# A change to a kernel

A Trainium2 kernel in raw Bass. Each change is traced through the code before it is run; then its result is given, and at the end why.

## The inputs

From the reference program:

~~~python
kernel_name = 'mk_hybrid_d1_jaxref_r8_fa6fb5'
~~~

The reference program's inputs, by name, type and shape:

~~~text
L0_attn_a_x: float32 [32, 256, 128]
L0_attn_a_wq_w: float32 [128, 128]
L0_attn_a_wq_b: float32 [128]
L0_attn_a_wk_w: float32 [128, 128]
L0_attn_a_wk_b: float32 [128]
L0_attn_a_wv_w: float32 [128, 128]
L0_attn_a_wv_b: float32 [128]
L0_attn_a_wo_w: float32 [128, 128]
L0_attn_a_wo_b: float32 [128]
L0_attn_a_qn_w: float32 [8]
L0_attn_a_kn_w: float32 [8]
L0_attn_b_W_Q: float32 [128, 128]
L0_attn_b_W_K: float32 [128, 128]
L0_attn_b_W_V: float32 [128, 128]
L0_ffn_w_gate: float32 [352, 128]
L0_ffn_w_up: float32 [352, 128]
L0_ffn_w_down: float32 [128, 352]
~~~

## The kernel

This version passes the check below. Parts that the changes do not touch are left out, as marked.

~~~python
from contextlib import ExitStack
import concourse.bass as bass
from concourse import mybir
P = 128
QD = 32
LAG_A1, LAG_A2, LAG_F, LAG_B = 0, 1, (2, 4), 3
DEPTH = 6
X_RING, Y_RING, OUT_RING, V_RING = 6, 3, 3, 2
NEG = -1.0e30
LN_EPS = 1e-5
RMS_EPS = 1e-5
CLIP = 10000.0
# ... lines 13 to 27 left out
class Turn:
# ... lines 29 to 31 left out
        T = Turn(self.eng, self.t, self.seqs)
        T.by, T.counts = by, self.counts
        return T
    def seq(self, lag):
        return self.t - (lag + self.by)
    def on(self, lag):
        return not self.known or 0 <= self.seq(lag) < self.seqs
    def value(self, lag, per, at):
        lag += self.by
        if self.known:
            return per * min(self.t - lag, self.seqs - 1) + at if self.t - lag < self.seqs else per * self.seqs
        if per > 2:
            if per not in self.counts:
                self.counts[per] = self.eng.snap(self.t * per)
            return self.counts[per] + (at - per * lag)
        if (lag, per, at) not in self.counts:
            self.counts[lag, per, at] = self.eng.snap(self.t * per + (at - per * lag))
        return self.counts[lag, per, at]
    def wait(self, event, lag, per=1, at=None):
        n = self.value(lag, per, per if at is None else at)
        if not self.known or n > 0:
            self.eng.wait_ge(event, n)
def build(nc, x_dram, wq, bq, wk, bk, wv, bv, wo, bo, qn_w, kn_w, W_Q, W_K, W_V, w_gate, w_up, w_down, out_dram):
    SEQS, L, D = x_dram.shape
    TILES = L // P
    H, HD = D // qn_w.shape[0], qn_w.shape[0]
    FF = w_gate.shape[0]
    FC = -(-FF // P)
    FT = FF - (FC - 1) * P
    FB, XB = FF // FP4_BLOCK, D // FP4_BLOCK
    H4 = QD // HD
    G = H // H4
    NJ = P // QD
    WIN = 2 * QD
    NP = L // (2 * QD)
    VW = HD + 1
    HP = H // 2
    NW = L // QD
    A_SCALE = float(HD) ** -0.5 / ROOT_LIFT ** 2
    B_SCALE = float(D) ** -0.5
    TURNS = SEQS + DEPTH
    assert TILES == 2 and D == P and H4 * G * HD == D
    x_v = x_dram.rearrange("s (i p) d -> s p i d", p=P)
    out_v = out_dram.rearrange("s (i p) d -> s p i d", p=P)
    with ExitStack() as ctx:
        def sb(name, shape, dt=F32):
            return ctx.enter_context(nc.sbuf_tensor(name, shape, dt))
        def bank(name, dt=F32):
            return ctx.enter_context(nc.psum_tensor(name, [P, 512 if dt == F32 else 1024], dt))
        def sem(name):
            return ctx.enter_context(nc.semaphore(name))
        w_raw = sb("w_raw", [P, 4, D])
        wb_raw = sb("wb_raw", [P, 2, D])
        w_v_b = sb("w_v_b", [P, D])
        ffn_raw = sb("ffn_raw", [P, 2 * FC * P + FF])
        ffn_r = sb("ffn_r", [P, 2 * FC * P + FF])
        ffn_q = sb("ffn_q", [P, 2 * FC * P + FF])
        WCOLS = 2 * FC * P + FF
        w_amax = sb("w_amax", [P, WCOLS // FP4_BLOCK])
        w_neg = sb("w_neg", [P, WCOLS // FP4_BLOCK])
        w_inv = sb("w_inv", [P, WCOLS // FP4_BLOCK])
        w_lift = sb("w_lift", [P, WCOLS], BF16)
        wqk_t = sb("wqk_t", [P, 2 * D])
        wv_t = sb("wv_t", [P, D])
        wo_t = sb("wo_t", [P, D])
        wb_t = sb("wb_t", [P, 2 * D])
        wqk_b = sb("wqk_b", [P, D])
        wgu_t = sb("wgu_t", [P, 2, FF])
        wd_t = sb("wd_t", [P, FC, D])
        w_z = sb("w_z", [P, 3, D])
        bias = sb("bias", [P, D])
        norm_w = sb("norm_w", [P, 2, HD])
        w_qk = sb("w_qk", [P, HD])
        w_diag = sb("w_diag", [P, D])
        k_mask = sb("k_mask", [P, H4])
        ident = sb("ident", [P, P])
        identb = sb("identb", [P, P], BF16)
# ... lines 109 to 121 stand in the diff
        qk_sq = sb("qk_sq", [P, TILES, 2, D])
        NR = 2 * TILES * H
        ms, ms_x = sb("ms", [P, NR]), sb("ms_x", [P, NR])
        rs_y = sb("rs_y", [P, 3, NR])
        rs_a = sb("rs_a", [P, NR])
        rs_b = sb("rs_b", [P, NR])
        rs_c = sb("rs_c", [P, NR])
        qk_n = sb("qk_n", [P, TILES, 2, D])
        v_s = sb("v_s", [P, TILES, D])
        v_win = sb("v_win", [P, V_RING, NW, 2, VW, HP])
        q_t = sb("q_t", [P, L])
        k_st = sb("k_st", [P, H4, QD + L])
        mx = sb("mx", [P, TILES, G * NJ])
        mx1 = sb("mx1", [P, TILES, G * NJ], BF16)
        mx2 = sb("mx2", [P, TILES, G * NJ], BF16)
        probs = sb("probs", [P, TILES, 2, 512])
        probs_t = sb("probs_t", [P, TILES, 2, 512])
        o_rs = sb("o_rs", [P, TILES * H])
        o_n = sb("o_n", [P, TILES * H, HD])
        o_bad = sb("o_bad", [P, TILES * H * HD], U8)
        o_t = sb("o_t", [P, L])
# ... lines 143 to 151 stand in the diff
        f_xu = sb("f_xu", [P, 2, TILES * D])
        f_xr = sb("f_xr", [P, 2, TILES * D])
        f_xq = sb("f_xq", [P, 2, TILES, D])
        f_xt = sb("f_xt", [P, 2, TILES, P])
        x_amax = sb("x_amax", [P, 2, TILES * XB])
        x_inv = sb("x_inv", [P, 2, TILES * XB])
        x_short = sb("x_short", [P, 2, TILES * XB])
        f_tanh = sb("f_tanh", [P, 2, TILES, FF])
        f_g = sb("f_g", [P, 2, TILES, FF])
        f_h = sb("f_h", [P, 2, TILES, FF])
        f_hs = sb("f_hs", [P, 2, TILES * FF])
        f_hlift = sb("f_hlift", [P, 2, TILES * FF], BF16)
        f_hu = sb("f_hu", [P, 2, TILES * FF])
        f_hr = sb("f_hr", [P, 2, TILES * FF])
        f_hq = sb("f_hq", [P, 2, TILES, FC * P])
        f_ht = sb("f_ht", [P, 2, TILES, FC, P])
# ... lines 168 to 176 stand in the diff
        b_nm = sb("b_nm", [P, TILES])
        b_p = sb("b_p", [P, 3 * P])
        b_pt = sb("b_pt", [P, 3 * P])
        b_sum = sb("b_sum", [P, TILES])
        b_rs = sb("b_rs", [P, TILES])
        ps_s = [bank("ps_s0"), bank("ps_s1")]
        ps_pt = bank("ps_pt")
        ps_a = bank("ps_a")
        ps_m = bank("ps_m")
        ps_g = bank("ps_g")
        ps_u = bank("ps_u")
# ... lines 188 to 203 stand in the diff
        w_centred, w_ps, w_evac, bw_ps, bw_evac = (sem(n) for n in ("w_centred", "w_ps", "w_evac", "bw_ps", "bw_evac"))
        k_mask_made, ffn_scale, ffn_step = (sem(n) for n in ("k_mask_made", "ffn_scale", "ffn_step"))
        ffn_lift, ffn_ps, ffn_evac = (sem(n) for n in ("ffn_lift", "ffn_ps", "ffn_evac"))
        def all_turns(eng, turn):
            for t in range(-1, TURNS):
                turn(Turn(eng, t, SEQS))
        block = ctx.enter_context(nc.Block())
        V_PARTS = 16 * 2 * 2 * NJ
        N_ROWS, N_W, N_B, N_FFN = 16 * 3, 16 * 7, 16 * 3, 16 * (2 * FC + 1)
        @block.sync
        def _(sp):
            sp.dma_start(x_ln[:, 0], x_v[0]).then_inc(done["x_loaded_0"], 16)
            for i, w in enumerate((bq, bk, bv)):
                sp.dma_start(w_z[:, i, D - 1:D], bass.AP(w.tensor, w.offset, [[1, P], [1, 1]])).then_inc(w_loads, 16)
            rows = [(bias[:], bo), (norm_w[:, 0, :], qn_w), (norm_w[:, 1, :], kn_w)]
            for dst, w in rows:
                sp.dma_start(dst, bass.AP(w.tensor, w.offset, [[0, P], [1, w.shape[0]]])).then_inc(x0_rows, 16)
            for w, wd in enumerate((w_gate, w_up)):
                for c in range(FC):
                    n = P if c < FC - 1 else FT
                    sp.dma_start(ffn_raw[0:n, (w * FC + c) * P:(w * FC + c) * P + D],
                                 wd[c * P:c * P + n, :]).then_inc(ffn_loads, 16)
            sp.dma_start(ffn_raw[:, 2 * FC * P:], w_down).then_inc(ffn_loads, 16)
            for dst, w in [(wb_raw[:, 0, :], W_Q), (wb_raw[:, 1, :], W_K), (w_v_b[:], W_V)]:
                sp.dma_start(dst, w).then_inc(b_loads, 16)
            def load_x(T):
                if T.seq(LAG_A1) == 0:
                    return
                T.wait(done["y1"], LAG_A1 + X_RING)
                q = T.seq(LAG_A1)
                sp.dma_start(x_ln[:, q % X_RING], x_v[q]).then_inc(done[f"x_loaded_{q % X_RING}"], 16)
            def place_v(T):
                T.wait(done["v_evac"], LAG_A1)
                T.wait(done["pv"], LAG_A1 + V_RING, 2 * TILES)
                q = T.seq(LAG_A1)
                if q == 0:
                    sp.wait_ge(zeroed, 2)
                for e in range(2):
                    rows = v_win[WIN * e:WIN * e + WIN, q % V_RING, :, e, 0:HD, :].rearrange("p w d h -> p w (d h)")
                    for j in range(NJ):
                        own = v_s[QD * j:QD * j + QD, :, e * D // 2:e * D // 2 + D // 2]
                        sp.dma_start(rows[QD:, j::NJ], own).then_inc(done["v_placed"], 16)
                        n = TILES if j + 1 < NJ else TILES - 1
                        sp.dma_start(rows[0:QD, j + 1::NJ], own[:, 0:n]).then_inc(done["v_placed"], 16)
            def store(T):
                T.wait(done["y_out_1"], LAG_F[1], TILES)
                q = T.seq(LAG_F[1])
                sp.dma_start(out_v[q], y_out[:, q % OUT_RING]).then_inc(done[f"out_stored_{q % OUT_RING}"], 16)
            def turn(T):
                TL, T2 = T.later(-2), T.later(2)
                if TL.on(LAG_A1): load_x(TL)
                if T.on(LAG_A1): place_v(T)
                if T2.on(LAG_F[1]): store(T2)
            all_turns(sp, turn)
            for r in range(OUT_RING):
                sp.wait_ge(done[f"out_stored_{r}"], 16 * len(range(r, SEQS, OUT_RING)))
        @block.gpsimd
# ... lines 261 to 268 stand in the diff
                pool.affine_select(out=m[:], in_=m[:], compare_op=ALU.not_equal, fill=1.0, base=0,
                                   pattern=[[-1, P]], channel_multiplier=1).then_inc(ident_made, 1)
            pool.wait_ge(ident_made, 4)
            def window_masks(T):
                if T.seq(LAG_A1):
                    return
                pool.memset(win_mask[:], 0.0).then_inc(win_made, 1)
                for base, step, slope in ((-1, 1, -1), (QD, -1, 1)):
                    pool.wait_ge(win_made, 1 if base < 0 else 1 + H4)
                    for h in range(H4):
                        m = win_mask[QD * h:QD * h + QD]
                        pool.affine_select(out=m, in_=m, compare_op=ALU.is_ge, fill=NEG, base=base,
                                           pattern=[[0, 2], [step, WIN]], channel_multiplier=slope).then_inc(win_made, 1)
                pool.wait_ge(win_made, 1 + 2 * H4)
                pool.memset(win_mask[:, 0, 0:QD], NEG).then_inc(win_made, 1)
            def triangle_mask(T):
                if T.seq(LAG_A1):
                    return
                pool.memset(tri_mask[:], 0.0).then_inc(tri_made, 1)
                pool.wait_ge(tri_made, 1)
                pool.affine_select(out=tri_mask[:], in_=tri_mask[:], compare_op=ALU.is_ge, fill=NEG, base=0,
                                   pattern=[[-1, P]], channel_multiplier=1).then_inc(tri_made, 1)
            def head_weights(T):
                if T.seq(LAG_A1):
                    return
                pool.wait_ge(x0_rows, N_ROWS)
                pool.tensor_tensor(w_qk[:], norm_w[:, 0], norm_w[:, 1], ALU.mult).then_inc(k_mask_made, 1)
            def weights_scaled(T):
                if T.seq(LAG_A1):
                    return
                pool.wait_ge(ffn_scale, 3)
                pool.tensor_tensor(ffn_q[:].rearrange("p (b k) -> p b k", k=FP4_BLOCK),
                                   ffn_raw[:].rearrange("p (b k) -> p b k", k=FP4_BLOCK),
                                   w_amax[:].unsqueeze(2).to_broadcast([P, WCOLS // FP4_BLOCK, FP4_BLOCK]), ALU.mult
                                   ).then_inc(ffn_step, 1)
            def weights_quantised(T):
                if T.seq(LAG_A1):
                    return
                pool.wait_ge(ffn_step, 3)
                pool.tensor_tensor(ffn_q[:].rearrange("p (b k) -> p b k", k=FP4_BLOCK),
# ... lines 309 to 329 stand in the diff
                    pool.wait_ge(x0_rows, N_ROWS)
                x = x_ln[:, T.seq(LAG_A1) % X_RING]
                pool.tensor_tensor(x, x, bias[:].unsqueeze(1).to_broadcast([P, TILES, D]), ALU.add).then_inc(done["x_biased"], 1)
            def x_scaled(T, c):
                T.wait(done[f"x_inv_{c}"], LAG_F[c])
                T.wait(done[f"f_xr_{c}"], LAG_F[c] + 1)
                pool.tensor_tensor(f_xs[:, c].rearrange("p i (b k) -> p (i b) k", k=FP4_BLOCK),
                                   f_xn[:, c].rearrange("p i (b k) -> p (i b) k", k=FP4_BLOCK),
                                   x_inv[:, c].unsqueeze(2).to_broadcast([P, TILES * XB, FP4_BLOCK]),
                                   ALU.mult).then_inc(done[f"f_xs_{c}"], 1)
            def x_quantised(T, c):
                T.wait(done[f"f_xr_{c}"], LAG_F[c])
                T.wait(done[f"f_xt_ps_{c}"], LAG_F[c] + 1)
                pool.tensor_tensor(f_xq[:, c].rearrange("p i (b k) -> p (i b) k", k=FP4_BLOCK),
                                   f_xr[:, c].rearrange("p (b k) -> p b k", k=FP4_BLOCK),
                                   x_short[:, c].unsqueeze(2).to_broadcast([P, TILES * XB, FP4_BLOCK]),
                                   ALU.mult).then_inc(done[f"f_xq_{c}"], 1)
            def h_scaled(T, c):
                T.wait(done[f"h_inv_{c}"], LAG_F[c])
                T.wait(done[f"f_hr_{c}"], LAG_F[c] + 1)
                pool.tensor_tensor(f_hs[:, c].rearrange("p (b k) -> p b k", k=FP4_BLOCK),
                                   f_h[:, c].rearrange("p i (b k) -> p (i b) k", k=FP4_BLOCK),
                                   h_inv[:, c].unsqueeze(2).to_broadcast([P, TILES * FB, FP4_BLOCK]),
                                   ALU.mult).then_inc(done[f"f_hs_{c}"], 1)
            def h_quantised(T, c, i):
                T.wait(done[f"f_hr_{c}"], LAG_F[c])
                T.wait(done[f"f_ht_ps_{c}"], LAG_F[c] + 1, TILES, i + 1)
                pool.tensor_tensor(f_hq[:, c, i, 0:FF].rearrange("p (b k) -> p b k", k=FP4_BLOCK),
                                   f_hr[:, c, i * FF:i * FF + FF].rearrange("p (b k) -> p b k", k=FP4_BLOCK),
                                   h_short[:, c, i * FB:i * FB + FB].unsqueeze(2).to_broadcast([P, FB, FP4_BLOCK]),
                                   ALU.mult).then_inc(done[f"f_hq_{c}"], 1)
            def qk_normed(T):
                T.wait(done["a1_vec"], LAG_A1, len(A1_STEPS), A1_STEPS.index("y2") + 1)
                T.wait(done["qk_t_ps"], LAG_A1 + 1)
                pool.tensor_tensor(qk_n[:].rearrange("p i a (h d) -> p (i a h) d", d=HD),
                                   qk_c[:].rearrange("p i a (h d) -> p (i a h) d", d=HD),
                                   rs_y[:, 2].unsqueeze(2).to_broadcast([P, NR, HD]), ALU.mult
                                   ).then_inc(done["qk_n"], 1)
            def turn(T):
                TE, T1, T2 = T.later(-1), T.later(1), T.later(2)
                if T1.on(LAG_A1): a_rstd_nb(T1)
                if T2.on(LAG_A1): x_biased(T2)
                if T1.on(LAG_A1): head_weights(T1)
                if T2.on(LAG_A1): weights_scaled(T2)
                if T2.on(LAG_F[0]): h_quantised(T2, 0, 0)
                if T2.on(LAG_F[0]): h_quantised(T2, 0, 1)
                if T2.on(LAG_A1): weights_quantised(T2)
                if T2.on(LAG_F[1]): h_scaled(T2, 1)
                if TE.on(LAG_A1): triangle_mask(TE)
                if T1.on(LAG_F[0]): f_rstd_nb(T1, 0)
                if T1.on(LAG_A1): window_masks(T1)
                if T1.on(LAG_F[0]): x_scaled(T1, 0)
# ... lines 382 to 392 left out
        def _(act):
# ... lines 394 to 450 left out
            def x_lift(T, c):
                T.wait(done[f"f_xs_{c}"], LAG_F[c])
                T.wait(done[f"f_xr_{c}"], LAG_F[c] + 1)
                act.activation(f_xlift[:, c], f_xs[:, c].rearrange("p i d -> p (i d)"), ACT.Abs,
                               scale=FP4_LIFT).then_inc(done[f"f_xlift_{c}"], 1)
            def x_t(T, c):
                T.wait(done[f"f_xt_ps_{c}"], LAG_F[c])
                T.wait(done[f"f_up_{c}"], LAG_F[c] + 1, TILES)
                copy(f_xt[:, c].rearrange("p i d -> p (i d)"), ps_u[:, 0:L]).then_inc(done[f"f_xt_{c}"], 1)
# ... lines 460 to 463 left out
            def normed(T, s, lag, x, rstd, nb, out, read):
                T.wait(done[s.format("nb")], lag)
                T.wait(done[read], lag + 1)
                for i in range(TILES):
                    z = act.activation(out[:, i], x[:, i], ACT.Identity, bias=nb[:, i:i + 1], scale=rstd[:, i:i + 1])
                z.then_inc(done[s.format("xn")], 1)
            def a_normed(T):
                normed(T, "a_{}", LAG_A1, x_ln[:, T.seq(LAG_A1) % X_RING], a_rstd, a_nb, a_xn, "a_xt_ps")
            def b_normed(T):
                normed(T, "b_{}", LAG_B, y_mid[:, T.seq(LAG_B) % Y_RING], b_rstd, b_nb, b_xn, "b_xt_ps")
            def f_normed(T, c):
                T.wait(done[f"f_vec_{c}"], LAG_F[c] + 1, len(F_STEPS), F_STEPS.index("x_amax") + 1)
                normed(T, "f_{}_%d" % c, LAG_F[c], y_in[:, c, T.seq(LAG_F[c]) % Y_RING], f_rstd[:, c], f_nb[:, c], f_xn[:, c], f"f_xs_{c}")
# ... lines 477 to 488 left out
            def a_x_transposed(T):
                T.wait(done["a_xt_ps"], LAG_A1)
                T.wait(done["v_ps"], LAG_A1 + 1)
                copy(a_xt[0:D - 1, QD:], ps_m[0:D - 1, 0:L]).then_inc(done["a_xt"], 1)
            def squares(T):
                T.wait(done["qk_clipped"], LAG_A1)
                T.wait(done["a1_vec"], LAG_A1 + 1, len(A1_STEPS), A1_STEPS.index("ms") + 1)
                act.activation(qk_sq[:].rearrange("p i a d -> p (i a d)"), qk_c[:].rearrange("p i a d -> p (i a d)"),
                               ACT.Square, scale=float(HD) ** -0.5).then_inc(done["qk_sq"], 1)
# ... lines 498 to 506 left out
            def b_x_transposed(T):
                T.wait(done["b_xt_ps"], LAG_B)
                T.wait(done["b_s_ps"], LAG_B + 1)
                copy(b_xt[:], ps_m[:, 0:L]).then_inc(done["b_xt"], 1)
            def b_tv_evac(T):
                T.wait(done["b_tv_ps"], LAG_B)
                T.wait(done["b_out"], LAG_B + 1)
                copy(b_tv[:], ps_m[:]).then_inc(done["b_tv"], 1)
            def b_exp(T):
                T.wait(done["b_vec"], LAG_B, len(B_STEPS), B_STEPS.index("nm") + 1)
                T.wait(done["b_pt_ps"], LAG_B + 1)
                T.wait(done["b_vec"], LAG_B + 1, len(B_STEPS))
                for i in range(TILES):
                    act.activation(b_p[:, i * P:i * P + P * (i + 1)], ps_m[:, i * P:i * P + P * (i + 1)], ACT.Exp,
                                   bias=b_nm[:, i:i + 1], accum_out=b_sum[:, i:i + 1]
                                   ).then_inc(done["b_p"], 1)
            def b_p_transposed(T):
                T.wait(done["b_pt_ps"], LAG_B)
                T.wait(done["b_out"], LAG_B + 1)
                copy(b_pt[:], ps_m[:, 0:3 * P]).then_inc(done["b_pt"], 1)
            def turn(T):
                TE, T1, T2 = T.later(-1), T.later(1), T.later(2)
                if T2.on(LAG_F[0]): h_t(T2, 0, 0)
                if T2.on(LAG_F[1]): h_lift(T2, 1)
                if T2.on(LAG_A1): v_evac(T2)
                if T1.on(LAG_F[0]): f_normed(T1, 0)
                if T2.on(LAG_A1): weights_lift(T2)
                if T1.on(LAG_A1): weights_evac(T1)
                if T1.on(LAG_A1): a_x_transposed(T1)
                if T2.on(LAG_F[0]): h_t(T2, 0, 1)
                if T1.on(LAG_A2): exp(T1, 0, 0)
                if T1.on(LAG_A2): exp(T1, 0, 1)
                if T1.on(LAG_F[0]): x_lift(T1, 0)
                if T1.on(LAG_A1): squares(T1)
                if T1.on(LAG_A2): probs_t_evac(T1, 0, 0)
                if T2.on(LAG_A1): gate_up_evac(T2, 0)
                if T1.on(LAG_F[0]): x_t(T1, 0)
                if T2.on(LAG_F[1]): h_t(T2, 1, 0)
                if T1.on(LAG_F[1]): f_normed(T1, 1)
                if T2.on(LAG_A1): b_product_evac(T2)
                if T1.on(LAG_F[0]): tanh(T1, 0, 0)
                if T1.on(LAG_A2): probs_t_evac(T1, 0, 1)
                if T1.on(LAG_B): b_normed(T1)
                if T1.on(LAG_F[1]): x_lift(T1, 1)
                if T1.on(LAG_F[0]): tanh(T1, 0, 1)
                if T2.on(LAG_F[1]): h_t(T2, 1, 1)
                if T1.on(LAG_A2): exp(T1, 1, 0)
                if T1.on(LAG_B): b_x_transposed(T1)
                if T1.on(LAG_A2): exp(T1, 1, 1)
                if T1.on(LAG_A1): b_weights_evac(T1)
                if T1.on(LAG_F[1]): x_t(T1, 1)
                if T1.on(LAG_A2): probs_t_evac(T1, 1, 0)
                if T1.on(LAG_B): b_tv_evac(T1)
                if T1.on(LAG_F[1]): tanh(T1, 1, 0)
                if T1.on(LAG_F[0]): h_lift(T1, 0)
                if T1.on(LAG_A2): probs_t_evac(T1, 1, 1)
                if T1.on(LAG_F[1]): tanh(T1, 1, 1)
                if T1.on(LAG_B): b_exp(T1)
                if T.on(LAG_A2): q_transposed(T)
                if T.on(LAG_A2): k_stacked(T)
                if T1.on(LAG_A2): o_transposed(T1)
                if T2.on(LAG_A1): gate_up_evac(T2, 1)
                if T1.on(LAG_B): b_p_transposed(T1)
                if T2.on(LAG_A1): down_evac(T2)
                if T.on(LAG_A1): a_normed(T)
# ... lines 572 to 597 stand in the diff
                return dve.scalar_tensor_tensor(out, lift, FP4_HALVES, xs, ALU.max, ALU.add)
            def dropped(out, u, lift):
                return dve.scalar_tensor_tensor(out, lift, FP4_HALVES, u, ALU.max, ALU.subtract)
            dve.memset(zeros[:], 0.0)
            dve.memset(f_hq[:, :, :, FF:], 0.0)
            dve.memset(k_st[:, :, 0:QD], 0.0)
            dve.memset(a_xt[0:96, 0:QD], 0.0)
            dve.memset(a_xt[96:P], 1.0)
            dve.memset(wd_t[FT:P, FC - 1, :], 0.0)
            for w in range(2):
                dve.memset(ffn_raw[FT:P, ((w + 1) * FC - 1) * P:((w + 1) * FC - 1) * P + D], 0.0)
            dve.memset(v_win[:], 0.0).then_inc(zeroed, 1)
            dve.wait_ge(zeroed, 1)
            for j in range(2):
                z = dve.memset(v_win[WIN * j:WIN * j + WIN, :, :, j, HD], 1.0)
            z.then_inc(zeroed, 1)
            def weights_centred(T):
                if T.seq(LAG_A1):
                    return
                dve.wait_ge(w_loads, N_W)
                for i in range(3):
                    z = dve.tensor_scalar(w_z[:, i, 0:D - 1], w_raw[:, i, 0:D - 1], w_raw[:, i, D - 1:D], None, ALU.subtract)
                z.then_inc(w_centred, 1)
            def head_masks(T):
                if T.seq(LAG_A1):
                    return
                dve.wait_ge(ident_made, 4)
                dve.wait_ge(k_mask_made, 1)
                dve.scalar_tensor_tensor(w_diag[:].rearrange("p (h d) -> p h d", d=HD),
                                         ident[:].rearrange("p (h d) -> p h d", d=HD), A_SCALE,
                                         w_qk[:].unsqueeze(1).to_broadcast([P, H, HD]), ALU.mult, ALU.mult
                                         ).then_inc(k_mask_made, 1)
                dve.wait_ge(k_mask_made, 2)
                dve.tensor_reduce(k_mask[:], w_diag[:].rearrange("p (g s d) -> p s g d", g=G, s=H4), AXY, ALU.add
                                  ).then_inc(k_mask_made, 1)
            def weight_scales(T):
                if T.seq(LAG_A1):
                    return
                dve.wait_ge(ffn_loads, N_FFN)
                dve.tensor_reduce(w_amax[:], ffn_raw[:].rearrange("p (b k) -> p b k", k=FP4_BLOCK), AX, ALU.max,
                                  apply_absolute_value=True).then_inc(ffn_scale, 1)
                dve.wait_ge(ffn_scale, 1)
                dve.tensor_scalar(w_neg[:], w_amax[:], -1.0 / FP4_TOP, -FP4_LEAST, ALU.mult, ALU.min)
                dve.tensor_scalar(w_inv[:], w_amax[:], FP4_SHORT / FP4_TOP, FP4_LEAST, ALU.mult, ALU.max
                                  ).then_inc(ffn_scale, 1)
                dve.wait_ge(ffn_scale, 2)
                dve.reciprocal(w_amax[:], w_inv[:]).then_inc(ffn_scale, 1)
            def weights_up(T):
                if T.seq(LAG_A1):
                    return
                dve.wait_ge(ffn_lift, 1)
                lifted(ffn_r[:], ffn_q[:], w_lift[:]).then_inc(ffn_step, 1)
# ... lines 650 to 654 left out
            def a1_step(T, step):
                T.wait(done["a1_vec"], LAG_A1, len(A1_STEPS), A1_STEPS.index(step) + 1)
            def a2_step(T, step):
                T.wait(done["a2_vec"], LAG_A2, len(A2_STEPS), A2_STEPS.index(step) + 1)
# ... lines 659 to 666 left out
            def smax_part2(T, i):
                T.wait(done["mx1"], LAG_A2, TILES, i + 1)
                dve.tensor_tensor(mx2[:, i], mx[:, i], mx1[:, i], ALU.subtract).then_inc(done["mx2"], 1)
            def qk_clip(T):
                T.wait(done["qk_ps"], LAG_A1)
                T.wait(done["qk_n"], LAG_A1 + 1)
                dve.tensor_scalar(qk_c[:].rearrange("p i a d -> p (i a d)"), ps_m[:], -CLIP, CLIP, ALU.max, ALU.min
                                  ).then_inc(done["qk_clipped"], 1)
            def ms_sum(T):
                T.wait(done["qk_sq"], LAG_A1)
                dve.tensor_reduce(ms[:], qk_sq[:].rearrange("p i a (h d) -> p (i a h) d", d=HD), AX, ALU.add
                                  ).then_inc(done["a1_vec"], 1)
            def ms_eps(T):
                a1_step(T, "ms")
                dve.tensor_scalar(ms_x[:], ms[:], RMS_EPS, 2 * RMS_EPS, ALU.add, ALU.max).then_inc(done["a1_vec"], 1)
            def seed(T):
                a1_step(T, "x")
                dve.tensor_scalar(rs_y[:, 0].bitcast(I32), ms_x[:].bitcast(I32), -0.5, float(RSQRT_SEED), ALU.mult, ALU.add
                                  ).then_inc(done["a1_vec"], 1)
            def root_a(T, j):
                a1_step(T, f"y{j}")
                if j == 0:
                    T.wait(done["qk_n"], LAG_A1 + 1)
                dve.tensor_tensor(rs_a[:], rs_y[:, j], rs_y[:, j], ALU.mult).then_inc(done["a1_vec"], 1)
            def root_b(T, j):
                a1_step(T, f"a{j}")
                dve.scalar_tensor_tensor(rs_b[:], rs_a[:], (1.0, -0.5 / ROOT_LIFT ** 2)[j], ms_x[:], ALU.mult, ALU.mult
                                         ).then_inc(done["a1_vec"], 1)
            def root_c(T):
                a1_step(T, "b0")
                dve.scalar_tensor_tensor(rs_c[:], rs_b[:], -10.0 / 3.0, rs_b[:], ALU.add, ALU.mult
                                         ).then_inc(done["a1_vec"], 1)
            def root_y(T, j):
                a1_step(T, ("c0", "b1")[j])
                dve.scalar_tensor_tensor(rs_y[:, j + 1], (rs_c, rs_b)[j][:], (5.0, 1.5)[j], rs_y[:, j], ALU.add, ALU.mult
                                         ).then_inc(done["a1_vec"], 1)
            def x_max(T, c):
                T.wait(done[f"f_xn_{c}"], LAG_F[c])
                dve.tensor_reduce(x_amax[:, c], f_xn[:, c].rearrange("p i (b k) -> p (i b) k", k=FP4_BLOCK), AX, ALU.max,
                                  apply_absolute_value=True).then_inc(done[f"f_vec_{c}"], 1)
            def x_scales(T, c):
                f_step(T, c, "x_amax")
                T.wait(done[f"f_xq_{c}"], LAG_F[c] + 1)
                dve.tensor_scalar(x_short[:, c], x_amax[:, c], FP4_SHORT / FP4_TOP, FP4_LEAST, ALU.mult, ALU.max
                                  ).then_inc(done[f"f_vec_{c}"], 1)
            def x_inverse(T, c):
                f_step(T, c, "x_short")
                T.wait(done[f"f_xs_{c}"], LAG_F[c] + 1)
                dve.reciprocal(x_inv[:, c], x_short[:, c]).then_inc(done[f"x_inv_{c}"], 1)
            def h_max(T, c):
                T.wait(done[f"f_h_{c}"], LAG_F[c], TILES)
                dve.tensor_reduce(h_amax[:, c], f_h[:, c].rearrange("p i (b k) -> p (i b) k", k=FP4_BLOCK), AX, ALU.max,
                                  apply_absolute_value=True).then_inc(done[f"f_vec_{c}"], 1)
            def h_scales(T, c):
                f_step(T, c, "h_amax")
                T.wait(done[f"f_hq_{c}"], LAG_F[c] + 1, TILES)
                dve.tensor_scalar(h_short[:, c], h_amax[:, c], FP4_SHORT / FP4_TOP, FP4_LEAST, ALU.mult, ALU.max
                                  ).then_inc(done[f"f_vec_{c}"], 1)
            def h_inverse(T, c):
                f_step(T, c, "h_short")
                T.wait(done[f"f_hs_{c}"], LAG_F[c] + 1)
                dve.reciprocal(h_inv[:, c], h_short[:, c]).then_inc(done[f"h_inv_{c}"], 1)
            def x_up(T, c):
                T.wait(done[f"f_xlift_{c}"], LAG_F[c])
                lifted(f_xu[:, c], f_xs[:, c].rearrange("p i d -> p (i d)"), f_xlift[:, c]
                       ).then_inc(done[f"f_vec_{c}"], 1)
            def x_round(T, c):
                f_step(T, c, "x_up")
                T.wait(done[f"f_xq_{c}"], LAG_F[c] + 1)
                dropped(f_xr[:, c], f_xu[:, c], f_xlift[:, c]).then_inc(done[f"f_xr_{c}"], 1)
            def h_up(T, c):
                T.wait(done[f"f_hlift_{c}"], LAG_F[c])
                lifted(f_hu[:, c], f_hs[:, c], f_hlift[:, c]).then_inc(done[f"f_vec_{c}"], 1)
            def h_round(T, c):
                f_step(T, c, "h_up")
                T.wait(done[f"f_hq_{c}"], LAG_F[c] + 1, TILES)
                dropped(f_hr[:, c], f_hu[:, c], f_hlift[:, c]).then_inc(done[f"f_hr_{c}"], 1)
            def gate(T, c, i):
                T.wait(done[f"f_tanh_{c}"], LAG_F[c], TILES, i + 1)
                T.wait(done[f"f_h_{c}"], LAG_F[c] + 1, TILES, i + 1)
                dve.scalar_tensor_tensor(f_g[:, c, i], f_tanh[:, c, i], 1.0, ps_g[:, 0:FF], ALU.add, ALU.mult
                                         ).then_inc(done[f"f_g_{c}"], 1)
            def h(T, c, i):
# ... lines 750 to 752 left out
                dve.tensor_tensor(f_h[:, c, i], f_g[:, c, i], ps_u[:, 0:FF], ALU.mult).then_inc(done[f"f_h_{c}"], 1)
            def f_residual(T, c, i):
                T.wait(done[f"f_down_{c}"], LAG_F[c], TILES, i + 1)
                q = T.seq(LAG_F[c])
                if c == 0:
                    out = y_mid[:, q % Y_RING, i]
# ... lines 759 to 762 left out
                dve.tensor_tensor(out, ps_x[:, FC * P:FC * P + D], y_in[:, c, q % Y_RING, i], ALU.add
                                  ).then_inc(done[f"y_out_{c}"], 1)
            def b_max(T):
                T.wait(done["b_s_ps"], LAG_B)
                T.wait(done["b_p"], LAG_B + 1, TILES)
                for i in range(TILES):
                    z = dve.tensor_reduce(b_nm[:, i:i + 1], ps_m[:, i * P:i * P + P * (i + 1)], AX, ALU.max, negate=True)
                z.then_inc(done["b_vec"], 1)
            def b_sums(T):
                T.wait(done["b_p"], LAG_B, TILES)
                dve.reciprocal(b_rs[:], b_sum[:]).then_inc(done["b_vec"], 1)
            def b_residual(T):
                T.wait(done["b_out"], LAG_B)
                T.wait(done["b_vec"], LAG_B, len(B_STEPS))
                q = T.seq(LAG_B) % Y_RING
                for i in range(TILES):
                    dve.scalar_tensor_tensor(y_in[:, 1, q, i], ps_m[:, i * P:i * P + P], b_rs[:, i:i + 1],
                                             y_mid[:, q, i], ALU.mult, ALU.add).then_inc(done["y3"], 1)
# ... lines 781 to 783 left out
            def o_normed(T):
                a2_step(T, "o_rs")
                T.wait(done["o_t_ps"], LAG_A2 + 1)
                dve.tensor_tensor(o_n[:], view(ps_a[:], 0, (VW, TILES * H), (1, HD)),
                                  o_rs[:].unsqueeze(2).to_broadcast([P, TILES * H, HD]), ALU.mult
                                  ).then_inc(done["a2_vec"], 1)
            def o_bad_found(T):
                a2_step(T, "o_n")
                dve.tensor_scalar(o_bad[:], o_n[:].rearrange("p a d -> p (a d)"), 0.0, 0.0, ALU.mult, ALU.not_equal
# ... lines 793 to 796 left out
            def a_residual(T):
                T.wait(done["a_out"], LAG_A2)
                T.wait(done["x_biased"], LAG_A2)
                q = T.seq(LAG_A2)
                dve.tensor_tensor(y_in[:, 0, q % Y_RING], ps_a[:, 0:L].rearrange("p (i d) -> p i d", d=D),
                                  x_ln[:, q % X_RING], ALU.add).then_inc(done["y1"], 1)
            def turn(T):
# ... lines 804 to 806 left out
                if T1.on(LAG_A1): a_stats(T1)
# ... lines 808 to 810 left out
                if T2.on(LAG_F[0]): h_up(T2, 0)
# ... lines 812 to 824 left out
                if T1.on(LAG_F[0]): f_stats(T1, 0)
# ... lines 826 to 832 left out
                if T2.on(LAG_F[1]): h_up(T2, 1)
# ... lines 834 to 840 left out
                if T1.on(LAG_F[1]): f_stats(T1, 1)
                if T1.on(LAG_A1): qk_clip(T1)
                if T1.on(LAG_F[0]): x_up(T1, 0)
# ... lines 844 to 848 left out
                if T1.on(LAG_B): b_stats(T1)
# ... lines 850 to 862 left out
                if T1.on(LAG_F[1]): x_up(T1, 1)
# ... lines 864 to 874 left out
        def _(pe):
# ... lines 876 to 917 left out
            def qk_transpose(T):
                T.wait(done["qk_n"], LAG_A2)
                T.wait(done["f_g_0"], LAG_F[0] + 1, TILES)
                T.wait(done["f_g_1"], LAG_F[1] + 1, TILES)
                for a in range(2):
                    for i in range(TILES):
                        z = pe.transpose(ps_g[:, a * L + i * P:a * L + i * P + P], qk_n[:, i, a], ident[:])
# ... lines 925 to 965 left out
            def values(T, i, r):
                if i + r == 0:
                    T.wait(done["y1"], LAG_A2 + 1)
# ... lines 969 to 979 left out
            def bank_left(T, what, c, i):
                if i:
                    T.wait(done[f"{what}_{c}"], LAG_F[c], TILES, i)
# ... lines 983 to 988 left out
            def gate(T, c, i):
# ... lines 990 to 994 left out
                mm(ps_g[:, 0:FF], f_xt[:, c, i], wgu_t[:, 0]).then_inc(done[f"f_gate_{c}"], 1)
            def up(T, c, i):
# ... lines 997 to 999 left out
                mm(ps_u[:, 0:FF], f_xt[:, c, i], wgu_t[:, 1]).then_inc(done[f"f_up_{c}"], 1)
            def x_transpose(T, c):
# ... lines 1002 to 1005 left out
                for i in range(TILES):
                    z = pe.transpose(ps_u[:, i * P:i * P + P], f_xq[:, c, i], ident[:])
# ... lines 1008 to 1019 left out
            def a_x_transpose(T):
                T.wait(done["a_xn"], LAG_A1)
                T.wait(done["v_evac"], LAG_A1 + 1)
                for i in range(TILES):
                    z = pe.transpose(ps_m[:, i * P:i * P + P], a_xn[:, i], ident[:])
                z.then_inc(done["a_xt_ps"], 1)
            def qk(T):
                T.wait(done["a_xt"], LAG_A1)
# ... lines 1028 to 1030 left out
                for i in range(TILES):
                    z = mm(ps_m[:, i * L:i * L + L], a_xt[:, QD + i * P:QD + i * P + P], wqk_t[:])
                z.then_inc(done["qk_ps"], 1)
            def v(T):
                T.wait(done["qk_clipped"], LAG_A1)
                T.wait(done["y3"], LAG_B, TILES)
                for i in range(TILES):
                    z = mm(ps_m[:, i * P:i * P + P], a_xt[:, QD + i * P:QD + i * P + P], wv_t[:])
                z.then_inc(done["v_ps"], 1)
            def b_x_transpose(T):
                T.wait(done["b_xn"], LAG_B)
                T.wait(done["qk_clipped"], LAG_A1)
                T.wait(done["v_evac"], LAG_A1 + 1)
                T.wait(done["y3"], LAG_B + 1, TILES)
                for i in range(TILES):
                    z = pe.transpose(ps_m[:, i * P:i * P + P], b_xn[:, i], ident[:])
                z.then_inc(done["b_xt_ps"], 1)
            def b_left_and_v(T):
                T.wait(done["b_xt"], LAG_B)
                if T.seq(LAG_B) == 0:
                    pe.wait_ge(bw_evac, 2)
                mm(ps_m[:, 0:L], wqk_b[:], b_xt[:])
                for i in range(TILES):
                    z = mm(ps_m[:, L + i * P:L + i * P + P], b_xt[:, i * P:i * P + P], w_v_b[:])
                z.then_inc(done["b_tv_ps"], 1)
            def b_scores(T):
                T.wait(done["b_tv"], LAG_B)
# ... lines 1058 to 1060 left out
                mm(ps_m[:, 0:P], b_tv[:, 0:P], b_xt[:, 0:P], False, True)
                mm(ps_m[:, P:3 * P], b_tv[:, P:2 * P], b_xt[:], False, False)
                mm(ps_m[:, 2 * P:3 * P], identb[:], tri_mask[:], False, True).then_inc(done["b_s_ps"], 1)
            def b_p_transpose(T):
                T.wait(done["b_p"], LAG_B, TILES)
                for k in range(3):
                    z = pe.transpose(ps_m[:, k * P:k * P + P], b_p[:, k * P:k * P + P], ident[:])
                z.then_inc(done["b_pt_ps"], 1)
            def b_values(T):
                T.wait(done["b_pt"], LAG_B)
                mm(ps_m[:, 0:P], b_pt[:, 0:P], b_tv[:, L:L + P])
                mm(ps_m[:, P:2 * P], b_pt[:, P:2 * P], b_tv[:, L:L + P], True, False)
                mm(ps_m[:, P:2 * P], b_pt[:, 2 * P:3 * P], b_tv[:, L + P:], False, True).then_inc(done["b_out"], 1)
# ... lines 1074 to 1157 left out
~~~

## The check

Each version is built for the chip and then run in the instruction-level simulator with its race detector on. The run must end, and the outputs must be finite and agree with the reference within bounds. A version can fail by a data race, a semaphore race, a deadlock, NaN or inf, wrong values, a read of memory that it has not written, or a refusal by the build. The simulator fills memory that was never written with NaN and refuses most reads of bytes that still belong to an earlier tile.

## Change 1, to the kernel above

~~~diff
--- before.py
+++ after.py
@@ -109,13 +109,10 @@
         win_mask = sb("win_mask", [P, 2, WIN], BF16)
         tri_mask = sb("tri_mask", [P, P], BF16)
         minus_half = sb("minus_half", [P, TILES])
-        ln_eps = sb("ln_eps", [P, TILES])
-        ln_zero = sb("ln_zero", [P, TILES])
         zeros = sb("zeros", [P, L])
         x_ln = sb("x_ln", [P, X_RING, TILES, D])
-        a_bn = sb("a_bn", [P, TILES, 6])
-        a_mv = sb("a_mv", [P, TILES, 2])
-        a_ve, a_nm, a_rstd, a_nb = (sb(f"a_{n}", [P, TILES]) for n in ("ve", "nm", "rstd", "nb"))
+        a_bn = sb("a_bn", [P, TILES, 3])
+        a_ve, a_rstd, a_nb = (sb(f"a_{n}", [P, TILES]) for n in ("ve", "rstd", "nb"))
         a_xn = sb("a_xn", [P, TILES, D])
         a_xt = sb("a_xt", [P, QD + L])
         qk_c = sb("qk_c", [P, TILES, 2, D])
@@ -143,9 +140,8 @@
         y_in = sb("y_in", [P, 2, Y_RING, TILES, D])
         y_mid = sb("y_mid", [P, Y_RING, TILES, D])
         y_out = sb("y_out", [P, OUT_RING, TILES, D])
-        f_bn = sb("f_bn", [P, 2, TILES, 6])
-        f_mv = sb("f_mv", [P, 2, TILES, 2])
-        f_ve, f_nm, f_rstd, f_nb = (sb(f"f_{n}", [P, 2, TILES]) for n in ("ve", "nm", "rstd", "nb"))
+        f_bn = sb("f_bn", [P, 2, TILES, 3])
+        f_ve, f_rstd, f_nb = (sb(f"f_{n}", [P, 2, TILES]) for n in ("ve", "rstd", "nb"))
         f_xn = sb("f_xn", [P, 2, TILES, D])
         f_xs = sb("f_xs", [P, 2, TILES, D])
         f_xlift = sb("f_xlift", [P, 2, TILES * D], BF16)
@@ -168,9 +164,8 @@
         h_amax = sb("h_amax", [P, 2, TILES * FB])
         h_inv = sb("h_inv", [P, 2, TILES * FB])
         h_short = sb("h_short", [P, 2, TILES * FB])
-        b_bn = sb("b_bn", [P, TILES, 6])
-        b_mv = sb("b_mv", [P, TILES, 2])
-        b_ve, b_nmean, b_rstd, b_nb = (sb(f"b_{n}", [P, TILES]) for n in ("ve", "nmean", "rstd", "nb"))
+        b_bn = sb("b_bn", [P, TILES, 3])
+        b_ve, b_rstd, b_nb = (sb(f"b_{n}", [P, TILES]) for n in ("ve", "rstd", "nb"))
         b_xn = sb("b_xn", [P, TILES, D])
         b_xt = sb("b_xt", [P, L])
         b_tv = sb("b_tv", [P, 2 * L])
@@ -188,16 +183,16 @@
         ps_x = bank("ps_x")
         names = [f"x_loaded_{r}" for r in range(X_RING)] + [f"out_stored_{r}" for r in range(OUT_RING)]
         names += """
-            a_aggr x_biased a_ve a_rstd a_nb a_xn a_xt_ps a_xt qk_ps qk_clipped qk_sq a1_vec qk_n
+            a_stats x_biased a_ve a_rstd a_nb a_xn a_xt_ps a_xt qk_ps qk_clipped qk_sq a1_vec qk_n
             v_ps v_evac v_placed qk_t_ps q_t k_st s_half s_ps mx mx1 mx2 s_shift p pt_ps pt pv a2_vec o_t_ps o_t a_out y1
-            b_vec b_aggr b_ve b_rstd b_nb b_xn b_xt_ps b_xt b_tv_ps b_tv b_s_ps b_p b_pt_ps b_pt b_out y3""".split()
+            b_vec b_stats b_ve b_rstd b_nb b_xn b_xt_ps b_xt b_tv_ps b_tv b_s_ps b_p b_pt_ps b_pt b_out y3""".split()
         for c in range(2):
-            names += [f"{n}_{c}" for n in """f_vec f_aggr f_ve f_rstd f_nb f_xn x_inv f_xs f_xlift f_xr f_xq f_xt_ps f_xt
+            names += [f"{n}_{c}" for n in """f_vec f_stats f_ve f_rstd f_nb f_xn x_inv f_xs f_xlift f_xr f_xq f_xt_ps f_xt
                 h_inv f_hs f_hlift f_hr f_hq f_gate f_up f_tanh f_g f_h f_ht_ps f_ht f_down y_out""".split()]
-        A1_STEPS = "stats ms x y0 a0 b0 c0 y1 a1 b1 y2".split()
+        A1_STEPS = "ms x y0 a0 b0 c0 y1 a1 b1 y2".split()
         A2_STEPS = "o_rs o_n o_bad o_ok".split()
-        B_STEPS = "stats nm rs".split()
-        F_STEPS = "stats x_amax x_short x_up h_amax h_short h_up".split()
+        B_STEPS = "nm rs".split()
+        F_STEPS = "x_amax x_short x_up h_amax h_short h_up".split()
         done = {n: sem(n) for n in names}
         x0_rows, w_loads, b_loads, ffn_loads = (sem(n) for n in ("x0_rows", "w_loads", "b_loads", "ffn_loads"))
         zeroed, ident_made, tri_made, win_made = (sem(n) for n in ("zeroed", "ident_made", "tri_made", "win_made"))
@@ -261,8 +256,6 @@
         def _(pool):
             pool.memset(ident[:], 0.0).then_inc(ident_made, 1)
             pool.memset(identb[:], 0.0).then_inc(ident_made, 1)
-            pool.memset(ln_eps[:], LN_EPS)
-            pool.memset(ln_zero[:], 0.0)
             pool.memset(minus_half[:], -0.5)
             pool.wait_ge(ident_made, 2)
             for m in (ident, identb):
@@ -309,21 +302,20 @@
                                    ffn_raw[:].rearrange("p (b k) -> p b k", k=FP4_BLOCK),
                                    w_neg[:].unsqueeze(2).to_broadcast([P, WCOLS // FP4_BLOCK, FP4_BLOCK]), ALU.mult
                                    ).then_inc(ffn_step, 1)
-            def rstd(T, s, lag, mv, ve, nm, rstd, nb):
-                T.wait(done[s.format("aggr")], lag)
+            def rstd(T, s, lag, bn, ve, rstd, nb):
+                T.wait(done[s.format("stats")], lag)
                 T.wait(done[s.format("xn")], lag + 1)
-                pool.tensor_tensor(ve, mv[:, :, 1], ln_eps[:], ALU.add).then_inc(done[s.format("ve")], 1)
-                pool.tensor_tensor(nm, ln_zero[:], mv[:, :, 0], ALU.subtract)
+                pool.tensor_scalar(ve, bn[:, :, 2], 1.0 / D, LN_EPS, ALU.mult, ALU.add).then_inc(done[s.format("ve")], 1)
                 T.wait(done[s.format("ve")], lag)
                 pool.tensor_tensor(rstd, ve, minus_half[:], ALU.pow).then_inc(done[s.format("rstd")], 1)
                 T.wait(done[s.format("rstd")], lag)
-                pool.tensor_tensor(nb, nm, rstd, ALU.mult).then_inc(done[s.format("nb")], 1)
+                pool.scalar_tensor_tensor(nb, bn[:, :, 1], -1.0, rstd, ALU.mult, ALU.mult).then_inc(done[s.format("nb")], 1)
             def a_rstd_nb(T):
-                rstd(T, "a_{}", LAG_A1, a_mv, a_ve[:], a_nm[:], a_rstd[:], a_nb[:])
+                rstd(T, "a_{}", LAG_A1, a_bn, a_ve[:], a_rstd[:], a_nb[:])
             def b_rstd_nb(T):
-                rstd(T, "b_{}", LAG_B, b_mv, b_ve[:], b_nmean[:], b_rstd[:], b_nb[:])
+                rstd(T, "b_{}", LAG_B, b_bn, b_ve[:], b_rstd[:], b_nb[:])
             def f_rstd_nb(T, c):
-                rstd(T, "f_{}_%d" % c, LAG_F[c], f_mv[:, c], f_ve[:, c], f_nm[:, c], f_rstd[:, c], f_nb[:, c])
+                rstd(T, "f_{}_%d" % c, LAG_F[c], f_bn[:, c], f_ve[:, c], f_rstd[:, c], f_nb[:, c])
             def x_biased(T):
                 T.wait(done["a_xn"], LAG_A1)
                 if T.seq(LAG_A1) == 0:
@@ -572,26 +564,20 @@
             all_turns(act, turn)
         @block.vector
         def _(dve):
-            def stats(T, s, lag, x, bn, mv, vec, steps, event, per=1):
+            def stats(T, s, lag, x, bn, event, per=1):
                 if event:
                     T.wait(done[event], lag, per)
                 T.wait(done[s.format("nb")], lag + 1)
-                for i in range(TILES):
-                    z = dve.bn_stats(bn[:, i], x[:, i])
-                z.then_inc(done[vec], 1)
-                T.wait(done[vec], lag, len(steps), steps.index("stats") + 1)
-                for i in range(TILES):
-                    z = dve.bn_aggr(mv[:, i], bn[:, i])
-                z.then_inc(done[s.format("aggr")], 1)
+                dve.bn_stats(bn.rearrange("p i k -> p (i k)"), x.rearrange("p i d -> p d i")).then_inc(done[s.format("stats")], 1)
             def a_stats(T):
                 q = T.seq(LAG_A1)
                 dve.wait_ge(done[f"x_loaded_{q % X_RING}"], 16 * (q // X_RING + 1))
-                stats(T, "a_{}", LAG_A1, x_ln[:, q % X_RING], a_bn, a_mv, "a1_vec", A1_STEPS, None)
+                stats(T, "a_{}", LAG_A1, x_ln[:, q % X_RING], a_bn[:], None)
             def f_stats(T, c):
-                stats(T, "f_{}_%d" % c, LAG_F[c], y_in[:, c, T.seq(LAG_F[c]) % Y_RING], f_bn[:, c], f_mv[:, c], f"f_vec_{c}", F_STEPS,
+                stats(T, "f_{}_%d" % c, LAG_F[c], y_in[:, c, T.seq(LAG_F[c]) % Y_RING], f_bn[:, c],
                       ("y1", "y3")[c], (1, TILES)[c])
             def b_stats(T):
-                stats(T, "b_{}", LAG_B, y_mid[:, T.seq(LAG_B) % Y_RING], b_bn, b_mv, "b_vec", B_STEPS, "y_out_0", TILES)
+                stats(T, "b_{}", LAG_B, y_mid[:, T.seq(LAG_B) % Y_RING], b_bn[:], "y_out_0", TILES)
             def f_step(T, c, step):
                 T.wait(done[f"f_vec_{c}"], LAG_F[c], len(F_STEPS), F_STEPS.index(step) + 1)
             def lifted(out, xs, lift):
~~~

### Trace

1. The diff, hunk by hunk.
 - Buffers: `ln_eps`, `ln_zero`, `a_mv`, `f_mv`, `b_mv`, `a_nm`, `f_nm`, `b_nmean` go. `a_bn` and `b_bn` shrink from [P,2,6] to [P,2,3], and `f_bn` from [P,2,2,6] to [P,2,2,3].
 - Semaphores: `a_aggr`, `b_aggr`, `f_aggr_0/1` become `a_stats`, `b_stats`, `f_stats_0/1`.
 - Step lists: "stats" leaves `A1_STEPS` (11 to 10), `B_STEPS` (3 to 2) and `F_STEPS` (8 to 7).
 - Pool start: two memsets go.
 - Pool `rstd`: `ve` comes from `bn[:, :, 2]` by `tensor_scalar`. `nb` comes from `bn[:, :, 1]` by `scalar_tensor_tensor`. The `nm` instruction goes.
 - Vector `stats`: two `bn_stats` and two `bn_aggr` become one `bn_stats` over `x.rearrange("p i d -> p d i")`. The wait on `done[vec]` between them goes.

2. What does the single `bn_stats` compute? The old pair wrote 6 numbers per tile, and `bn_aggr` folded them into 2. Six numbers for one row fit two triples (count, mean, sum of squared deviations), one for the even and one for the odd elements of the stream. The new input walks d outer and i inner, so the stream is x[0,0], x[1,0], x[0,1], x[1,1], up to x[1,127]. That is 256 elements. Even positions are tile 0 and odd positions tile 1, 128 each. The output [P,6] then splits as `bn[:,0]` = triple of tile 0 and `bn[:,1]` = triple of tile 1. The Trainium skill does not state this layout; the 6-wide output that an aggregation must follow supports it.

3. Is the arithmetic right under that layout? `ve = bn[:, :, 2] * (1.0 / D) + LN_EPS`, with D = 128 elements per triple, gives variance plus eps if slot 2 is count times variance. The old `ve` was `mv[:, :, 1] + ln_eps`, the same quantity. `nb = bn[:, :, 1] * -1.0 * rstd` is minus mean times rstd, the same as the old `nm * rstd`. If slot 2 were plain variance, it would be 128 times too small. The factor matches the form in which even and odd parts can be merged, so no contradiction appears in the code.

4. Shapes. `a_bn[:]` is [P,2,3], contiguous, and merges to [P,6]. `f_bn[:, c]` has strides 3 and 1 over 2 by 3, so it merges too, starting at element 0 or 6. The input has three dims: partition, d step 1 count 128, i step 128 count 2. Partitions remain dim 0, so the operand rule in the Trainium skill's SBUF page holds. For `x_ln[:, q % X_RING]` the slot is 256 contiguous elements, and index 127 + 128 = 255 is its last. `y_in[:, c, slot]` and `y_mid[:, slot]` have the same inner layout. Nothing runs past a slot.

5. Are the new Pool instructions legal? Both take SBUF operands only; `bn`, `ve`, `nb` and `rstd` all come from `sb`, so the PSUM prohibition is not touched. `tensor_scalar` uses two immediates with mult and add on fp32. `scalar_tensor_tensor` has one immediate and two [P,2] tensors. The read `bn[:, :, 2]` steps 3 elements of 4 bytes, which is aligned. The Trainium skill does not list either form for GpSimd by name, so a residual doubt remains about the builder.

6. First writer before first read. For sequence 0, `stats` waits for `x_loaded_0` >= 16, then `bn_stats` increments `a_stats` to 1. Pool's `T.wait(done[s.format("stats")], lag)` wants 1. For sequence 5 it wants 6, and for the last SEQS. One increment per sequence, so counts agree. `"f_{}_%d" % 0` formatted with "stats" gives `f_stats_0`, which is in the names list; `a_stats` and `b_stats` are there as well.

7. Can the next `bn_stats` overwrite `bn` while Pool still reads it? Pool now reads `bn` twice: in `ve` and in the final `nb`. Vector keeps `T.wait(done[s.format("nb")], lag + 1)`. For sequence 1 this asks nb >= 1. The increment sits on the last reader, which itself followed waits on `rstd` and, before it, `ve`. Both reads are finished. That wait therefore also covers the longer life of `bn`.

8. Pool to Pool. The Pool cores are not ordered by program order alone, but `ve` to `rstd` keeps its wait on `ve`, and `rstd` to `nb` keeps its wait on `rstd`. The removed `nm` had been covered by neither its own increment nor its own wait; its input is now `bn`, which the stats wait covers. `ve`, `rstd` and `nb` are overwritten for sequence n only after `xn` reached n, and ScalarE's `normed` waited for `nb` first. `minus_half` is still written before `pool.wait_ge(ident_made, 4)`.

9. Step counts after the removal. In the printed lines, `ms_sum` is the first increment of `a1_vec`: value 1, and `ms_eps` waits for index("ms") + 1 = 1. `seed` waits 2, and `root_a(0)` waits 3 after `seed`. The end is y2 = 10 per sequence, and `qk_normed` asks 10·s + 10. For `f_vec`: x_amax 1, x_short 2, x_up 3, h_amax 4, h_short 5, h_up 6. That is six names; the old list with "stats" had 7, so step 1's 8 and 7 are corrected to 7 and 6. Each of the six functions increments once. For `b_vec`: `b_max` 1, `b_sums` 2. `b_exp` waits 1 for "nm" and 2 per earlier sequence, and `b_residual` waits len = 2.

10. Does interleaving across sequences break the shared counter? In the Vector turn, `h_up(T2, 0)` stands before `f_stats(T1, 0)`, so sequence s-1 reaches its sixth increment before x_amax of s. Dropping "stats" leaves the remaining order unchanged. `value` with `per` 2 differs from `per` 3 only when turns are unknown; the printed `all_turns` passes Python integers.

11. Does the removed Vector wait protect anything else? It stood between `bn_stats` and `bn_aggr`, the only pair with that hazard, and `bn_aggr` is gone. `x_biased` changes `x_ln` in place but waits for `a_xn`, which follows `nb`, which follows `a_stats`; the statistics read is finished by then. ScalarE's accesses are untouched. No new circular wait appears, since the new event fires no later than the old aggregate did.

12. Weighing: the riskiest access is the interleaved `bn_stats`, with raw slots 1 and 2 read by Pool. Its bytes are closed by the `stats` wait and by the `nb` wait at `lag + 1`, and its arithmetic by 128 elements per triple and `1.0 / D`. What remains is the unlisted triple layout and the Pool operand forms. A pass is forecast.

Verdict before the run: it passes the check (chance of passing: 80 in 100).

### Result

The version was refused by the build.

~~~text
ValueError: I-791: Engine Pool is invalid for TensorScalarPtr instruction. Must be DVE. A scalar_tensor_tensor runs only on the Vector engine (DVE), and the compiler refuses the program. Use nc.vector.scalar_tensor_tensor
  line 204, in all_turns: turn(Turn(eng, t, SEQS))
  line 362, in turn: if T1.on(LAG_A1): a_rstd_nb(T1)
  line 314, in a_rstd_nb: rstd(T, "a_{}", LAG_A1, a_bn, a_ve[:], a_rstd[:], a_nb[:])
  line 312, in rstd: pool.scalar_tensor_tensor(nb, bn[:, :, 1], -1.0, rstd, ALU.mult, ALU.mult).then_inc(done[s.format("nb")], 1)
~~~

## Trying a fix

Step 5 named this doubt: it left open whether the builder takes `scalar_tensor_tensor` on Pool. The message settles it at line 312, the `nb` line that change 1 added; lines 314, 362 and 204 are its callers. The negation and the product need forms that Pool accepts.

~~~diff
--- before.py
+++ after.py
@@ -306,9 +306,10 @@
                 T.wait(done[s.format("stats")], lag)
                 T.wait(done[s.format("xn")], lag + 1)
+                pool.tensor_scalar(nb, bn[:, :, 1], -1.0, 0.0, ALU.mult, ALU.add)
                 pool.tensor_scalar(ve, bn[:, :, 2], 1.0 / D, LN_EPS, ALU.mult, ALU.add).then_inc(done[s.format("ve")], 1)
                 T.wait(done[s.format("ve")], lag)
                 pool.tensor_tensor(rstd, ve, minus_half[:], ALU.pow).then_inc(done[s.format("rstd")], 1)
                 T.wait(done[s.format("rstd")], lag)
-                pool.scalar_tensor_tensor(nb, bn[:, :, 1], -1.0, rstd, ALU.mult, ALU.mult).then_inc(done[s.format("nb")], 1)
+                pool.tensor_tensor(nb, nb, rstd, ALU.mult).then_inc(done[s.format("nb")], 1)
             def a_rstd_nb(T):
                 rstd(T, "a_{}", LAG_A1, a_bn, a_ve[:], a_rstd[:], a_nb[:])
~~~

The build had passed the `ve` line's `tensor_scalar` before it stopped, and the negation uses the same form. `nb` holds minus the mean until the last product; the waits on `xn`, `ve` and `rstd` order both writes, and no count or buffer changes. The negation has no increment of its own, as `nm` had none. The Vector block comes later, so the interleaved `bn_stats` is still untried by the build and is the main risk. A pass is likelier than not. Chance of passing: 85 in 100.

The patched version passed the check.

The run confirms that the build accepts the patched Pool lines and that `bn_stats` over the interleaved input gives values within bounds; the patched version was not run on a chip. The patch cures the fault, since the refused instruction is gone. It gives up the fused `nb` line: Pool again issues a separate negation, now written into `nb`, so the change's saving of one instruction in `rstd` is lost.

## Why change 1 failed

The rule that decides the case comes from the message: a `scalar_tensor_tensor` may be issued only on the Vector engine. No count, shape or semaphore value takes part. Before the change, `rstd` stayed within the rule because its arithmetic on Pool was all `tensor_tensor`: one subtracted the mean from `ln_zero`, and another multiplied the result by `rstd`.

On a chip. The build refuses this version, so no program exists and nothing reaches a chip.

The trace in hindsight. Step 5 went wrong. It asked "Are the new Pool instructions legal?" and settled operand memory, immediates and alignment. Its last sentence kept "a residual doubt remains about the builder", yet step 12 carried that doubt only as a remainder and forecast a pass. That `scalar_tensor_tensor` may issue on Pool was never established.

The printed code held a hint, not a proof: every printed `scalar_tensor_tensor` of the original kernel is a `dve.` call, and the original `rstd` on Pool spent a separate `nm` instruction on a negation that the fused form would absorb.

Step 1 also miscounted: it gave `F_STEPS` as 8 to 7, and step 9 rightly corrected this to 7 and 6. Steps 2 and 3 inferred the layout of the `bn_stats` triples; the patched version keeps that use and the `1.0 / D` factor, and it passed the check. The doubt in step 5 about `tensor_scalar` on Pool is settled too, since the patched version uses it for both `ve` and the negation.

To carry over. When a change puts an instruction form on an engine where the printed kernel does not use it, check that the engine accepts that instruction before checking its operands; `scalar_tensor_tensor` is refused on Pool and must be on the Vector engine.
